# A change to a kernel

A Trainium2 kernel in Tile for eight cores. Each change is traced through the code before it is run; then its result is given, and at the end why.

## The inputs

From the reference program:

~~~python
kernel_name = 'mk_prb_d1_jaxref_r4_f2f730'
~~~

The reference program's inputs, by name, type and shape, before any split over the cores:

~~~text
L0_attn_x: bfloat16 [16, 512, 256]
L0_attn_Wq: bfloat16 [256, 256]
L0_attn_Wk: bfloat16 [256, 256]
L0_attn_Wv: bfloat16 [256, 256]
L0_attn_Wo: bfloat16 [256, 256]
L0_ffn_router_w: bfloat16 [32, 256]
L0_ffn_router_bias: bfloat16 [32]
L0_ffn_gate_w: bfloat16 [32, 128, 256]
L0_ffn_up_w: bfloat16 [32, 128, 256]
L0_ffn_down_w: bfloat16 [32, 256, 128]
L0_ffn_sgate_w: bfloat16 [512, 256]
L0_ffn_sup_w: bfloat16 [512, 256]
L0_ffn_sdown_w: bfloat16 [256, 512]
~~~

## The kernel

This version passes the check below.

~~~python
import math
from concourse import mybir, bass
from concourse.libnrt import ArmIdentity, get_dma_mask_from_physical
BF = mybir.dt.bfloat16
F32 = mybir.dt.float32
I32 = mybir.dt.int32
U32 = mybir.dt.uint32
U16 = mybir.dt.uint16
F16 = mybir.dt.float16
A = mybir.ActivationFunctionType
OP = mybir.AluOpType
AX = mybir.AxisListType
GRP = [list(range(8))]
def input_shard_spec():
    return {"L0_attn_x": (("core_a", "core_b", "hbm"), None, None)}
def kernel(tc, ins, outs):
    nc = tc.nc
    out = outs[0]
    x_d = ins["L0_attn_x"][:, :, :].rearrange("b t d -> (b t) d")
    w_d = {k: ins["L0_" + k] for k in ("attn_Wq", "attn_Wk", "attn_Wv", "attn_Wo", "ffn_router_w", "ffn_router_bias",
                                       "ffn_gate_w", "ffn_up_w", "ffn_down_w", "ffn_sgate_w", "ffn_sup_w", "ffn_sdown_w")}
    with tc.sbuf_pool(name="c", bufs=1) as cp, tc.sbuf_pool(name="w", bufs=2) as wp:
        xt = cp.tile([128, 8, 256], BF, name="xt")
        for b in range(2):
            nc.sync.dma_start(out=xt[:, 4 * b:4 * b + 4, :], in_=x_d[512 * b:512 * b + 512, :].rearrange("(j p) d -> p j d", p=128))
        def load_n(eng, name, src, c, tag=None):
            t = (wp.tile([128, c, src.shape[1]], BF, name=name, tag=tag, bufs=4) if tag else
                 cp.tile([128, c, src.shape[1]], BF, name=name))
            eng.dma_start(out=t[:], in_=src.rearrange("(c p) d -> p c d", p=128))
            return t
        rw = cp.tile([32, 256], BF, name="rw")
        nc.scalar.dma_start(out=rw[:], in_=w_d["ffn_router_w"][:, :])
        rb = cp.tile([128, 32], BF, name="rb")
        nc.scalar.dma_start(out=rb[:], in_=w_d["ffn_router_bias"][:].partition_broadcast(128))
        wkN = load_n(nc.scalar, "wkN", w_d["attn_Wk"][:, :], 2)
        wqN = load_n(nc.scalar, "wqN", w_d["attn_Wq"][:, :], 2)
        wvN = load_n(nc.scalar, "wvN", w_d["attn_Wv"][:, :], 2)
        sgN = load_n(nc.scalar, "sgN", w_d["ffn_sgate_w"][:, :], 4, "yk")
        suN = load_n(nc.scalar, "suN", w_d["ffn_sup_w"][:, :], 4, "yk")
        sdN = load_n(nc.scalar, "sdN", w_d["ffn_sdown_w"][:, :], 2, "yk")
        woN = load_n(nc.scalar, "woN", w_d["attn_Wo"][:, :], 2)
        xT = cp.tile([128, 2, 1024], BF, name="xT")
        for c in range(2):
            nc.sync.dma_start_transpose(out=xT[:, c, :], in_=x_d[:, c * 128:(c + 1) * 128])
        gT = cp.tile([128, 2, 4096], BF, name="gT")
        uT = cp.tile([128, 2, 4096], BF, name="uT")
        dT = cp.tile([128, 1, 8192], BF, name="dT")
        g_d = w_d["ffn_gate_w"][:, :, :].rearrange("e h d -> (e h) d")
        u_d = w_d["ffn_up_w"][:, :, :].rearrange("e h d -> (e h) d")
        d_d = w_d["ffn_down_w"][:, :, :].rearrange("e d h -> (e d) h")
        for o in range(4):
            for (t, src) in ((gT, g_d), (uT, u_d)):
                for c in range(2):
                    nc.sync.dma_start_transpose(out=t[:, c, 1024 * o:1024 * o + 1024], in_=src[1024 * o:1024 * o + 1024, c * 128:(c + 1) * 128])
            for c in range(2):
                r = 2048 * o + 1024 * c
                nc.sync.dma_start_transpose(out=dT[:, 0, r:r + 1024], in_=d_d[r:r + 1024, :])
        z = cp.tile([128, 128], BF, name="z")
        nc.vector.memset(z[:], 0.0)
        ident = cp.tile([128, 128], BF, name="ident")
        nc.gpsimd.affine_select(out=ident[:], in_=z[:], pattern=[[-1, 128]], compare_op=OP.not_equal, fill=1.0,
                                base=0, channel_multiplier=1)
        pi = cp.tile([128, 2], I32, name="pi")
        nc.gpsimd.iota(pi[:, 0:1], pattern=[[0, 1]], base=0, channel_multiplier=1)
        ti = wp.tile([128, 512], I32, name="ti", tag="y")
        nc.gpsimd.iota(ti[:], pattern=[[1, 512]], base=0, channel_multiplier=0)
        ones = cp.tile([128, 128], BF, name="ones")
        nc.vector.memset(ones[:], 1.0)
        cmask = cp.tile([128, 128], BF, name="cmask")
        nc.gpsimd.affine_select(out=cmask[:], in_=ones[:], pattern=[[1, 128]], compare_op=OP.is_ge, fill=0.0,
                                base=0, channel_multiplier=-1)
        onh = cp.tile([128, 128], F16, name="onh")
        nc.vector.memset(onh[:], 1.0)
        tri = cp.tile([128, 128], F16, name="tri")
        nc.gpsimd.affine_select(out=tri[:], in_=onh[:], pattern=[[1, 128]], compare_op=OP.is_gt, fill=0.0,
                                base=0, channel_multiplier=-1)
        pm = cp.tile([128, 2], I32, name="pm")
        nc.vector.tensor_scalar(out=pm[:, 0:1], in0=pi[:, 0:1], scalar1=7, scalar2=None, op0=OP.bitwise_and)
        nc.vector.tensor_scalar(out=pm[:, 1:2], in0=pi[:, 0:1], scalar1=16, scalar2=None, op0=OP.bitwise_and)
        pf = cp.tile([128, 4], F32, name="pf")
        nc.vector.tensor_scalar(out=pf[:, 0:1], in0=pm[:, 0:1], scalar1=-0.125, scalar2=None, op0=OP.mult)
        nc.vector.tensor_scalar(out=pf[:, 1:2], in0=pm[:, 1:2], scalar1=-0.25 / 16, scalar2=0.25,
                                op0=OP.mult, op1=OP.add)
        nc.vector.memset(pf[:, 2:3], 10000.0)
        ve = cp.tile([128, 8], F32, name="ve")
        mh = cp.tile([128, 4], F32, name="mh")
        nc.vector.memset(mh[:], -0.5)
        nc.gpsimd.tensor_tensor(out=pf[:, 3:4], in0=pf[:, 2:3], in1=pf[:, 0:1], op=OP.pow)
        nc.vector.tensor_scalar(out=pf[:, 3:4], in0=pf[:, 3:4], scalar1=1.0 / (2 * math.pi), scalar2=None, op0=OP.mult)
        ang = wp.tile([128, 512], F32, name="ang", tag="y")
        nc.vector.tensor_scalar(out=ang[:], in0=ti[:], scalar1=pf[:, 3:4], scalar2=pf[:, 1:2], op0=OP.mult, op1=OP.add)
        cs = cp.tile([128, 512], F32, name="cs")
        nc.vector.tensor_scalar(out=cs[:], in0=ang[:], scalar1=12582912.0, scalar2=None, op0=OP.add)
        const_last = nc.vector.scalar_tensor_tensor(out=ang[:], in0=cs[:], scalar=12582912.0, in1=ang[:], op0=OP.subtract, op1=OP.subtract)
        id2i = cp.tile([128, 16], I32, name="id2i")
        nc.gpsimd.iota(id2i[:], pattern=[[256, 4], [0, 4]], base=0, channel_multiplier=2)
        id2 = cp.tile([128, 16], F16, name="id2")
        nc.vector.tensor_copy(out=id2[:], in_=id2i[:])
        iorep = cp.tile([128, 128, 16], F16, name="iorep")
        m16a = cp.tile([128, 8], F16, name="m16a")
        m16 = cp.tile([128, 8], F16, name="m16")
        s16 = cp.tile([128, 8, 16], F16, name="s16")
        s16r = cp.tile([128, 16], F32, name="s16r")
        fold = cp.tile([128, 4, 2, 16], BF, name="fold")
        i4 = ident[:].rearrange("p (a b c) -> p a b c", a=4, b=2)
        foldm = fold[:].rearrange("p a b c -> p (a b c)")
        wqE = cp.tile([128, 2, 512], BF, name="wqE")
        wkE = cp.tile([128, 2, 512], BF, name="wkE")
        wvT = cp.tile([128, 2, 256], BF, name="wvT")
        woT = cp.tile([128, 2, 256], BF, name="woT")
        sgT = cp.tile([128, 2, 512], BF, name="sgT")
        suT = cp.tile([128, 2, 512], BF, name="suT")
        sdT = cp.tile([128, 4, 256], BF, name="sdT")
        rwT = cp.tile([128, 2, 32], BF, name="rwT")
        xn = cp.tile([128, 8, 256], BF, name="xn")
        xnT = cp.tile([128, 2, 512, 2], BF, name="xnT")
        vaug = cp.tile([128, 8, 16, 17], BF, name="vaug")
        res = xn
        acc = cp.tile([128, 8, 256], F32, name="acc")
        st = cp.tile([128, 8, 6], F32, name="st")
        mv = cp.tile([128, 8, 2], F32, name="mv")
        rstd = cp.tile([128, 8], F32, name="rstd")
        nmr = cp.tile([128, 8], F32, name="nmr")
        idx = cp.tile([128, 2, 32, 8], U16, name="idx")
        swr = cp.tile([128, 32], F32, name="swr")
        rbf = cp.tile([128, 32], F32, name="rbf")
        sli = cp.tile([128, 8, 4], I32, name="sli")
        dg = cp.tile([128, 8, 128, 4], BF, name="dg")
        with tc.psum_pool(name="pS", bufs=2) as pS, tc.psum_pool(name="pM", bufs=2) as pM, \
                tc.psum_pool(name="pY", bufs=1) as pY, tc.psum_pool(name="pO", bufs=1) as pO, tc.tile_pool(name="dr", bufs=1, space=bass.MemoryType.DRAM) as dr:
            yd = [dr.tile([4096, 256], BF, name="yd%d" % b) for b in range(2)]
            dve_last = [None]
            pool_last = [None]
            def layernorm(b):
                js = slice(4 * b, 4 * b + 4)
                for j in range(4 * b, 4 * b + 4):
                    nc.vector.bn_stats(out=st[:, j, :], in_=xt[:, j, :])
                    nc.vector.bn_aggr(out=mv[:, j, :], in_=st[:, j, :])
                nc.vector.tensor_scalar(out=ve[:, js], in0=mv[:, js, 1], scalar1=1e-5, scalar2=None, op0=OP.add)
                pool_last[0] = nc.gpsimd.tensor_tensor(out=rstd[:, js], in0=ve[:, js], in1=mh[:, 0:4], op=OP.pow)
                nc.vector.scalar_tensor_tensor(out=nmr[:, js], in0=mv[:, js, 0], scalar=-1.0, in1=rstd[:, js], op0=OP.mult, op1=OP.mult)
            def PP(b):
                return pY if b else pM
            def TG(b):
                return "y" if b else "gu"
            def normalize(b):
                for j in range(4 * b, 4 * b + 4):
                    nc.gpsimd.tensor_scalar(out=xn[:, j, :], in0=xt[:, j, :], scalar1=rstd[:, j:j + 1], scalar2=nmr[:, j:j + 1],
                                            op0=OP.mult, op1=OP.add)
                for kt in range(2):
                    pt = (pY if b else pS).tile([128, 4, 128], BF, name="pt", tag="y" if b else "s")
                    for j in range(4):
                        nc.tensor.transpose(pt[:, j, :], xn[:, 4 * b + j, kt * 128:(kt + 1) * 128], ident[:])
                    if True:
                        nc.scalar.activation(xnT[:, b, :, kt], pt[:].rearrange("p j t -> p (j t)"), A.Copy)
            def load_router():
                pt = pY.tile([128, 2, 32], BF, name="ptr", tag="y")
                for kt in range(2):
                    nc.tensor.transpose(pt[:, kt, :], rw[:, kt * 128:(kt + 1) * 128], ident[0:32, 0:32])
                nc.vector.tensor_copy(out=rwT[:], in_=pt[:])
                ps = pY.tile([128, 32], F32, name="psr", tag="y")
                for kt in range(2):
                    nc.tensor.matmul(ps[:], lhsT=ones[:], rhs=rwT[:, kt, :], start=kt == 0, stop=kt == 1)
                nc.vector.tensor_copy(out=swr[:], in_=ps[:])
                nc.vector.tensor_copy(out=rbf[:], in_=rb[:])
            def wtrans(src, nr, nk, pool, tag):
                pt = pool.tile([128, nk, nr * 128], BF, name="ptw", tag=tag)
                for k in range(nk):
                    for r in range(nr):
                        nc.tensor.transpose(pt[:, k, r * 128:r * 128 + 128], src[:, r, k * 128:k * 128 + 128], ident[:])
                return pt
            def ext(src, dst):
                pt = wtrans(src, 2, 2, pS, "s")
                v = pt[:].rearrange("p k (h i) -> p (k h) i", h=16)
                d = dst[:].rearrange("p k (h i) -> p (k h) i", h=16)
                nc.scalar.activation(d[:, :, 0:16], v[:, :, :], A.Copy)
                nc.scalar.activation(d[:, :, 16:24], v[:, :, 8:16], A.Copy, scale=-1.0)
                nc.scalar.activation(d[:, :, 24:32], v[:, :, 0:8], A.Copy)
            def wcopy(src, dst, nr, nk, pool, tag):
                pt = wtrans(src, nr, nk, pool, tag)
                nc.scalar.activation(dst[:], pt[:], A.Copy)
            def route(b):
                js = slice(4 * b, 4 * b + 4)
                def bj(t):
                    return t.unsqueeze(1).to_broadcast([128, 4, 32])
                def be(t):
                    return t.unsqueeze(2).to_broadcast([128, 4, 32])
                pr = PP(b).tile([128, 4, 32], F32, name="pr", tag=TG(b))
                for j in range(4):
                    for kt in range(2):
                        nc.tensor.matmul(pr[:, j, :], lhsT=xT[:, kt, (4 * b + j) * 128:(4 * b + j + 1) * 128], rhs=rwT[:, kt, :],
                                         start=kt == 0, stop=kt == 1)
                t1 = wp.tile([128, 4, 32], F32, name="t1")
                lg = wp.tile([128, 4, 32], F32, name="lg")
                nc.vector.tensor_tensor(out=t1[:], in0=bj(swr[:]), in1=be(nmr[:, js]), op=OP.mult)
                nc.vector.tensor_tensor(out=t1[:], in0=t1[:], in1=bj(rbf[:]), op=OP.add)
                nc.vector.tensor_tensor(out=lg[:], in0=pr[:], in1=be(rstd[:, js]), op=OP.mult)
                nc.vector.tensor_tensor(out=lg[:], in0=lg[:], in1=t1[:], op=OP.add)
                mx = wp.tile([128, 4], F32, name="mx")
                nc.vector.tensor_reduce(out=mx[:], in_=lg[:], axis=AX.X, op=OP.max)
                nc.vector.tensor_tensor(out=lg[:], in0=lg[:], in1=be(mx[:]), op=OP.subtract)
                ex = wp.tile([128, 4, 32], F32, name="ex")
                nc.scalar.activation(ex[:], lg[:], A.Exp)
                v8 = wp.tile([128, 4, 8], F32, name="v8")
                i8x = wp.tile([128, 4, 8], U32, name="i8x")
                for j in range(4):
                    nc.vector.max(out=v8[:, j, :], in_=ex[:, j, :])
                for j in range(4):
                    nc.vector.max_index(out=i8x[:, j, :], in_max=v8[:, j, :], in_values=ex[:, j, :])
                ek = wp.tile([128, 4, 4], F16, name="ek")
                nc.vector.tensor_copy(out=ek[:], in_=i8x[:, :, 0:4])
                ohe = wp.tile([128, 32, 16], F16, name="ohe")
                nc.vector.tensor_tensor(out=ohe[:], in0=iorep[:, 0:32, :],
                                        in1=ek[:].rearrange("p j k -> p (j k)").unsqueeze(1).to_broadcast([128, 32, 16]), op=OP.is_equal)
                mk2 = wp.tile([128, 32, 4, 2], F16, name="mk2")
                o4 = ohe[:].rearrange("p e (j k) -> p e j k", j=4)
                nc.vector.tensor_tensor(out=mk2[:], in0=o4[:, :, :, 0:2], in1=o4[:, :, :, 2:4], op=OP.add)
                msk = wp.tile([128, 32, 4], F16, name="msk")
                nc.vector.tensor_tensor(out=msk[:], in0=mk2[:, :, :, 0], in1=mk2[:, :, :, 1], op=OP.add)
                prk = PP(b).tile([128, 4, 32], F32, name="prk", tag=TG(b))
                for jj in range(4):
                    for j2 in range(jj + 1):
                        nc.tensor.matmul(prk[:, jj, :], lhsT=tri[:] if j2 == jj else onh[:], rhs=msk[:, :, j2],
                                         start=j2 == 0, stop=j2 == jj)
                ohid = wp.tile([128, 32, 16], F16, name="ohid")
                nc.vector.tensor_tensor(out=ohid[:], in0=ohe[:], in1=id2[:].unsqueeze(1).to_broadcast([128, 32, 16]), op=OP.mult)
                rk1 = wp.tile([128, 32, 4, 4], F16, name="rk1")
                nc.vector.tensor_tensor(out=rk1[:], in0=ohe[:].rearrange("p e (j k) -> p e j k", j=4),
                                        in1=prk[:].rearrange("p j e -> p e j").unsqueeze(3).to_broadcast([128, 32, 4, 4]), op=OP.mult)
                rk = wp.tile([128, 16], F32, name="rk")
                nc.vector.tensor_reduce(out=rk[:], in_=rk1[:].rearrange("p e j k -> p (j k) e"), axis=AX.X, op=OP.add)
                rkh = wp.tile([128, 16], F16, name="rkh")
                nc.vector.tensor_copy(out=rkh[:], in_=rk[:])
                ohc = wp.tile([128, 128, 16], F16, name="ohc", tag="hs")
                nc.vector.tensor_tensor(out=ohc[:], in0=iorep[:], in1=rkh[:].unsqueeze(1).to_broadcast([128, 128, 16]), op=OP.is_equal)
                plt = PP(b).tile([128, 32], F32, name="plt", tag=TG(b))
                for jk in range(16):
                    nc.tensor.matmul(plt[:], lhsT=ohc[:, :, jk], rhs=ohid[:, :, jk], start=jk == 0, stop=jk == 15)
                lm = wp.tile([128, 8, 32], F16, name="lm")
                nc.vector.tensor_tensor(out=lm[:], in0=plt[:].unsqueeze(1).to_broadcast([128, 8, 32]),
                                        in1=m16[:].unsqueeze(2).to_broadcast([128, 8, 32]), op=OP.mult)
                pix = PP(b).tile([128, 8, 32], F32, name="pix", tag=TG(b))
                nc.tensor.matmul(pix[:].rearrange("p a e -> p (a e)"), lhsT=s16[:].rearrange("p a c -> p (a c)"),
                                 rhs=lm[:].rearrange("p a e -> p (a e)"), start=True, stop=True)
                dve_last[0] = nc.vector.tensor_copy(out=idx[:, b].rearrange("p e a -> p a e"), in_=pix[:])
                sl = wp.tile([128, 16], F32, name="sl")
                nc.vector.scalar_tensor_tensor(out=sl[:], in0=ek[:].rearrange("p j k -> p (j k)"), scalar=128.0, in1=rk[:], op0=OP.mult, op1=OP.add)
                nc.vector.tensor_scalar(out=sli[:, js, :], in0=sl[:].rearrange("p (j k) -> p j k", j=4), scalar1=4095.0, scalar2=None, op0=OP.min)
                return ex, v8, ek, rk
            def route_tail(b, ex, v8, ek, rk):
                js = slice(4 * b, 4 * b + 4)
                zz = wp.tile([128, 4], F32, name="zz")
                nc.vector.tensor_reduce(out=zz[:], in_=ex[:], axis=AX.X, op=OP.add)
                s4 = wp.tile([128, 4], F32, name="s4")
                nc.vector.tensor_reduce(out=s4[:], in_=v8[:, :, 0:4], axis=AX.X, op=OP.add)
                nc.vector.scalar_tensor_tensor(out=s4[:], in0=zz[:], scalar=1e-12, in1=s4[:], op0=OP.mult, op1=OP.max)
                nc.vector.reciprocal(out=s4[:], in_=s4[:])
                wk = wp.tile([128, 4, 4], BF, name="wk")
                nc.vector.tensor_tensor(out=wk[:], in0=v8[:, :, 0:4], in1=s4[:].unsqueeze(2).to_broadcast([128, 4, 4]), op=OP.mult)
                for j in range(4):
                    nc.vector.tensor_tensor(out=dg[:, 4 * b + j], in0=idrep[:], in1=wk[:, j, :].unsqueeze(1).to_broadcast([128, 128, 4]), op=OP.mult)
            def vproj(b):
                pv = pS.tile([128, 4, 256], F32, name="pv", tag="s")
                for j in range(4):
                    for kt in range(2):
                        nc.tensor.matmul(pv[:, j, :], lhsT=xnT[:, b, j * 128:j * 128 + 128, kt],
                                         rhs=wvT[:, kt, :], start=kt == 0, stop=kt == 1)
                nc.scalar.activation(vaug[:, 4 * b:4 * b + 4, :, 0:16], pv[:].rearrange("p j (h i) -> p j h i", h=16), A.Copy)
            act_last = [None]
            def swiglu(o, p, n):
                th = wp.tile([128, 256], BF, name="th", bufs=3)
                act_last[0] = nc.scalar.activation(th[:, 0:n], p[:, 0, 0:n], A.Silu)
                nc.vector.tensor_tensor(out=o, in0=th[:, 0:n], in1=p[:, 1, 0:n], op=OP.mult)
            def moe_group(b, q):
                xg = wp.tile([128, 512, 2], BF, name="xg", bufs=4)
                nc.gpsimd.indirect_copy(xg[:], xnT[:, b], idx[:, b, 4 * q:4 * q + 4, :].rearrange("p e a -> p (e a)"),
                                        i_know_this_is_slow=True)
                y = wp.tile([128, 4, 256], BF, name="y")
                for e2 in range(2):
                    p = pM.tile([128, 2, 256], F32, name="gu", tag="gu")
                    for (s, w) in ((0, gT), (1, uT)):
                        for ee in range(2):
                            e4 = 2 * e2 + ee
                            e = 4 * q + e4
                            for kt in range(2):
                                nc.tensor.matmul(p[:, s, ee * 128:ee * 128 + 128], lhsT=w[:, kt, e * 128:e * 128 + 128],
                                                 rhs=xg[:, e4 * 128:e4 * 128 + 128, kt], start=kt == 0, stop=kt == 1)
                    hh = wp.tile([128, 256], BF, name="hh", bufs=3)
                    swiglu(hh[:], p, 256)
                    py = pY.tile([128, 2, 256], F32, name="py", tag="y")
                    for ee in range(2):
                        e = 4 * q + 2 * e2 + ee
                        nc.tensor.matmul(py[:, ee, :], lhsT=hh[:, ee * 128:ee * 128 + 128], rhs=dT[:, 0, e * 256:e * 256 + 256],
                                         start=True, stop=True)
                    if e2 == 0:
                        nc.scalar.activation(y[:, 0:2, :], py[:], A.Copy)
                    else:
                        nc.vector.tensor_copy(out=y[:, 2:4, :], in_=py[:])
                nc.sync.dma_start(out=yd[b][512 * q:512 * q + 512, :].rearrange("(e c) d -> c e d", e=4), in_=y[:])
            qs, ks = {}, {}
            def qk(b, g):
                gs = slice(g * 128, (g + 1) * 128)
                if b == 0:
                    pk = pM.tile([128, 512], F32, name="pk", tag="gu")[:]
                    pq = pM.tile([128, 512], F32, name="pq", tag="gu")[:]
                else:
                    p = pS.tile([128, 2, 512], F32, name="pqk", tag="s")
                    pk, pq = p[:, 0, :], p[:, 1, :]
                for (p, w) in ((pk, wkE), (pq, wqE)):
                    for kt in range(2):
                        nc.tensor.matmul(p, lhsT=w[:, kt, gs], rhs=xnT[:, b, :, kt], start=kt == 0, stop=kt == 1)
                kc = wp.tile([128, 512], BF, name="kc")
                qs[b, g] = wp.tile([128, 512], BF, name="qs", bufs=4)
                ks[b, g] = wp.tile([128, 512], BF, name="ks", bufs=4)
                nc.vector.tensor_tensor(out=kc[:], in0=pk, in1=cs[:], op=OP.mult)
                nc.vector.tensor_tensor(out=qs[b, g][:], in0=pq, in1=cs[:], op=OP.mult)
                p2 = pO.tile([128, 512], F32, name="pk2", tag="o")
                nc.tensor.matmul(p2[:], lhsT=foldm, rhs=kc[:], start=True, stop=True)
                nc.scalar.activation(ks[b, g][:], p2[:], A.Copy)
            def attn_group(b, g, osb):
                k_, q_ = ks[b, g], qs[b, g]
                E = wp.tile([128, 4, 1280], BF, name="E")
                eo = [0, 512, 1024, 896]
                def score(dst, h, j):
                    nc.tensor.matmul(dst, lhsT=k_[32 * h:32 * h + 32, 128 * j:128 * j + 128],
                                     rhs=q_[32 * h:32 * h + 32, 128 * j:512], start=True, stop=True)
                for js, n in (((0,), 512), ((1, 3), 512), ((2,), 256)):
                    for hp in range(2):
                        ps = pS.tile([128, 2, 512], F32, name="ps", tag="s")
                        o = 0
                        for j in js:
                            for h2 in range(2):
                                score(ps[:, h2, o:o + 512 - 128 * j], 2 * hp + h2, j)
                            o += 512 - 128 * j
                        act_last[0] = nc.scalar.activation(E[:, 2 * hp:2 * hp + 2, eo[js[0]]:eo[js[0]] + n], ps[:, :, 0:n], A.Exp, scale=0.25)
                for j in range(4):
                    nc.vector.tensor_tensor(out=E[:, :, eo[j]:eo[j] + 128], in0=E[:, :, eo[j]:eo[j] + 128],
                                            in1=cmask[:].unsqueeze(1).to_broadcast([128, 4, 128]), op=OP.mult)
                po = pO.tile([128, 4, 4, 17], F32, name="po", tag="o")
                for i in range(4):
                    for h in range(4):
                        for j in range(i + 1):
                            c0 = eo[j] + 128 * (i - j)
                            nc.tensor.matmul(po[:, i, h, :], lhsT=E[:, h, c0:c0 + 128],
                                             rhs=vaug[:, 4 * b + j, 4 * g + h, :], start=j == 0, stop=j == i)
                rl = wp.tile([128, 4, 4], F32, name="rl")
                nc.vector.reciprocal(out=rl[:], in_=po[:, :, :, 16])
                nc.vector.tensor_tensor(out=osb[:, :, 4 * g:4 * g + 4, :], in0=po[:, :, :, 0:16],
                                        in1=rl[:].unsqueeze(3).to_broadcast([128, 4, 4, 16]), op=OP.mult)
            def shared(b):
                hs = wp.tile([128, 4, 512], BF, name="hs")
                for c in range(4):
                    for h in range(2):
                        p = pM.tile([128, 2, 256], F32, name="gu", tag="gu")
                        for (s, w) in ((0, sgT), (1, suT)):
                            for kt in range(2):
                                nc.tensor.matmul(p[:, s, :], lhsT=w[:, kt, c * 128:c * 128 + 128],
                                                 rhs=xnT[:, b, h * 256:h * 256 + 256, kt], start=kt == 0, stop=kt == 1)
                        swiglu(hs[:, c, h * 256:h * 256 + 256], p, 256)
                return hs
            def attn_out(b, osb, hs):
                oT = wp.tile([128, 2, 512], BF, name="oT", bufs=1)
                for kt in range(2):
                    pt = pO.tile([128, 4, 128], BF, name="pt", tag="o")
                    for i in range(4):
                        nc.tensor.transpose(pt[:, i, :], osb[:, i, 8 * kt:8 * kt + 8, :], ident[:])
                    nc.vector.tensor_copy(out=oT[:, kt, :], in_=pt[:].rearrange("p j t -> p (j t)"))
                for i in range(0, 4, 2):
                    pf2 = pO.tile([128, 2, 256], F32, name="pf2", tag="o")
                    for ii in range(2):
                        ts = slice((i + ii) * 128, (i + ii) * 128 + 128)
                        for kt in range(2):
                            nc.tensor.matmul(pf2[:, ii, :], lhsT=oT[:, kt, ts], rhs=woT[:, kt, :], start=kt == 0, stop=False)
                        for c in range(4):
                            nc.tensor.matmul(pf2[:, ii, :], lhsT=hs[:, c, ts], rhs=sdT[:, c, :], start=False, stop=c == 3)
                    nc.vector.tensor_tensor(out=acc[:, 4 * b + i:4 * b + i + 2, :], in0=pf2[:], in1=xt[:, 4 * b + i:4 * b + i + 2, :], op=OP.add)
            last = [None]
            def gather(b):
                yks = []
                for i in range(4):
                    yk = wp.tile([128, 4, 256], BF, name="yk", bufs=4)
                    yks.append(yk)
                    for k in range(4):
                        last[0] = nc.gpsimd.indirect_dma_start(out=yk[:, k, :], out_offset=None, in_=yd[b][:, :],
                                                               in_offset=bass.IndirectOffsetOnAxis(ap=sli[:, 4 * b + i, k:k + 1], axis=0))
                return yks
            def combine(b, yks):
                for i in range(0, 4, 2):
                    pc = pY.tile([128, 2, 256], F32, name="pc", tag="y")
                    for ii in range(2):
                        for k in range(4):
                            nc.tensor.matmul(pc[:, ii, :], lhsT=dg[:, 4 * b + i + ii, :, k], rhs=yks[i + ii][:, k, :],
                                             start=k == 0, stop=k == 3)
                    nc.vector.tensor_tensor(out=res[:, 4 * b + i:4 * b + i + 2, :], in0=pc[:],
                                            in1=acc[:, 4 * b + i:4 * b + i + 2, :], op=OP.add)
            nc.scalar.activation(cs[:], ang[:], A.Sin, scale=-6.2831845)
            nc.vector.tensor_reduce(out=s16r[:], in_=ident[:].rearrange("p (a b) -> p b a", a=8), axis=AX.X, op=OP.add)
            nc.vector.tensor_copy(out=s16[:], in_=s16r[:].unsqueeze(1).to_broadcast([128, 8, 16]))
            for s in range(2):
                const_last = nc.vector.tensor_tensor(out=fold[:, :, s, :], in0=i4[:, :, 0, :], in1=i4[:, :, 1, :], op=OP.add)
            with tc.issue_after(const_last.ins):
                layernorm(0)
                load_router()
            with tc.issue_after(pool_last[0].ins):
                nc.gpsimd.tensor_copy(out=iorep[:], in_=ti[:, 0:128].unsqueeze(2).to_broadcast([128, 128, 16]))
                idrep = cp.tile([128, 128, 4], BF, name="idrep")
                nc.gpsimd.affine_select(out=m16a[:], in_=onh[:, 0:8], pattern=[[-16, 8]], compare_op=OP.is_ge, fill=0.0,
                                        base=0, channel_multiplier=1)
                nc.gpsimd.affine_select(out=m16[:], in_=m16a[:], pattern=[[16, 8]], compare_op=OP.is_ge, fill=0.0,
                                        base=15, channel_multiplier=-1)
                nc.gpsimd.memset(vaug[:, :, :, 16], 1.0)
            rt0 = route(0)
            idx0 = dve_last[0]
            normalize(0)
            ext(wkN, wkE)
            ext(wqN, wqE)
            wcopy(wvN, wvT, 2, 2, pS, "s")
            osb = [wp.tile([128, 4, 16, 16], BF, name="osb") for _ in range(2)]
            qk(0, 0)
            vproj(0)
            qk(0, 1)
            attn_group(0, 0, osb[0])
            with tc.issue_after(idx0.ins):
                layernorm(1)
                rt1 = route(1)
            normalize(1)
            for g in range(1, 4):
                if g < 3:
                    qk(0, g + 1)
                attn_group(0, g, osb[0])
            with tc.issue_after(act_last[0].ins):
                for q in range(8):
                    moe_group(0, q)
                wcopy(sgN, sgT, 4, 2, pO, "o")
                wcopy(suN, suT, 4, 2, pO, "o")
                wcopy(sdN, sdT, 2, 4, pO, "o")
                wcopy(woN, woT, 2, 2, pO, "o")
                hs0 = shared(0)
                for q in range(8):
                    moe_group(1, q)
                hs1 = shared(1)
            silu_last = act_last[0]
            yA = gather(0)
            yB = gather(1)
            tc.hold_ready_signals(GRP, behind=last[0].ins)
            nc.scalar.activation(idrep[:], ident[:].unsqueeze(2).to_broadcast([128, 128, 4]), A.Copy)
            vproj(1)
            qk(1, 0)
            qk(1, 1)
            with tc.issue_after(dve_last[0].ins):
                route_tail(0, *rt0)
                route_tail(1, *rt1)
            qk(1, 2)
            qk(1, 3)
            attn_out(0, osb[0], hs0)
            combine(0, yA)
            PA = {}
            for k in range(128):
                a = ArmIdentity(k, n=128)
                PA[a.logical] = a.pa
            pid = nc.sync.partition_id()
            def send(pieces):
                for arm in tc.SwitchCoreId([mybir.EngineType.Pool]):
                    r = arm.logical % 8
                    t = PA[arm.logical - r]
                    m = get_dma_mask_from_physical(arm.pa.phys, t.phys)
                    for (d, j0, n, sem) in pieces:
                        cc.remote_dma(d[:, r], res[:, j0:j0 + n, :], remote_sem=sem, pid=t.pnc,
                                      routing_id=t.rid, dma_engine_mask=m)
                    if r == 0:
                        tot = 0
                        for s in range(8):
                            tot += bin(get_dma_mask_from_physical(PA[arm.logical + s].phys, t.phys)).count("1")
                        for (d, j0, n, sem) in pieces:
                            cc.wait_inc(sem, tot, acquire=[d])
                with tc.If(pid == 0):
                    for (d, j0, n, sem) in pieces:
                        for r in range(8):
                            nc.sync.dma_start(out=out[2 * r + j0 // 4, 128 * (j0 % 4):128 * (j0 % 4 + n), :].rearrange("(j p) d -> p j d", p=128), in_=d[:, r])
            dA = gT[:].rearrange("p a b -> p (a b)").rearrange("p (r j d) -> p r j d", r=8, j=4)
            dB = uT[:].rearrange("p a b -> p (a b)").rearrange("p (r j d) -> p r j d", r=8, j=4)
            with tc.collective(replica_groups=GRP, shared_outs=[dA, dB], sems=3) as cc:
                send([(dA, 0, 4, cc.sems[0])])
                for g in range(4):
                    with tc.issue_after(silu_last.ins):
                        attn_group(1, g, osb[1])
                attn_out(1, osb[1], hs1)
                combine(1, yB)
                send([(dB[:, :, 0:2], 4, 2, cc.sems[1]), (dB[:, :, 2:4], 6, 2, cc.sems[2])])
~~~

## The check

Each version is built for the chip and then run in the instruction-level simulator with its race detector on. The run must end, and the outputs must be finite and agree with the reference within bounds. A version can fail by a data race, a semaphore race, a deadlock, NaN or inf, wrong values, a read of memory that it has not written, or a refusal by the build. The simulator fills memory that was never written with NaN and refuses most reads of bytes that still belong to an earlier tile. Tile gives a tile its slot at its first write; tiles of one tag take their slots in the order in which the code first writes them, while other ready work may be reordered; a deadlock over slots is found when the kernel is built.

## Change 1, to the kernel above

~~~diff
--- before.py
+++ after.py
@@ -90,6 +90,9 @@
         ang = wp.tile([128, 512], F32, name="ang", tag="y")
         nc.vector.tensor_scalar(out=ang[:], in0=ti[:], scalar1=pf[:, 3:4], scalar2=pf[:, 1:2], op0=OP.mult, op1=OP.add)
         cs = cp.tile([128, 512], F32, name="cs")
+        cneg = cp.tile([128, 128], F32, name="cneg")
+        nc.gpsimd.affine_select(out=cneg[:], in_=z[:], pattern=[[-1, 128]], compare_op=OP.is_ge, fill=-1e30,
+                                base=0, channel_multiplier=1)
         nc.vector.tensor_scalar(out=cs[:], in0=ang[:], scalar1=12582912.0, scalar2=None, op0=OP.add)
         const_last = nc.vector.scalar_tensor_tensor(out=ang[:], in0=cs[:], scalar=12582912.0, in1=ang[:], op0=OP.subtract, op1=OP.subtract)
         id2i = cp.tile([128, 16], I32, name="id2i")
@@ -126,10 +129,13 @@
         rbf = cp.tile([128, 32], F32, name="rbf")
         sli = cp.tile([128, 8, 4], I32, name="sli")
         dg = cp.tile([128, 8, 128, 4], BF, name="dg")
+        RL = cp.tile([128, 2, 4, 4, 4], F32, name="RL")
         with tc.psum_pool(name="pS", bufs=2) as pS, tc.psum_pool(name="pM", bufs=2) as pM, \
                 tc.psum_pool(name="pY", bufs=1) as pY, tc.psum_pool(name="pO", bufs=1) as pO, tc.tile_pool(name="dr", bufs=1, space=bass.MemoryType.DRAM) as dr:
             yd = [dr.tile([4096, 256], BF, name="yd%d" % b) for b in range(2)]
             dve_last = [None]
+            rts = {}
+            s4s = {}
             pool_last = [None]
             def layernorm(b):
                 js = slice(4 * b, 4 * b + 4)
@@ -246,6 +252,7 @@
                 sl = wp.tile([128, 16], F32, name="sl")
                 nc.vector.scalar_tensor_tensor(out=sl[:], in0=ek[:].rearrange("p j k -> p (j k)"), scalar=128.0, in1=rk[:], op0=OP.mult, op1=OP.add)
                 nc.vector.tensor_scalar(out=sli[:, js, :], in0=sl[:].rearrange("p (j k) -> p j k", j=4), scalar1=4095.0, scalar2=None, op0=OP.min)
+                rts[b] = (ex, v8, msk, rk)
                 return ex, v8, ek, rk
             def route_tail(b, ex, v8, ek, rk):
                 js = slice(4 * b, 4 * b + 4)
@@ -255,6 +262,7 @@
                 nc.vector.tensor_reduce(out=s4[:], in_=v8[:, :, 0:4], axis=AX.X, op=OP.add)
                 nc.vector.scalar_tensor_tensor(out=s4[:], in0=zz[:], scalar=1e-12, in1=s4[:], op0=OP.mult, op1=OP.max)
                 nc.vector.reciprocal(out=s4[:], in_=s4[:])
+                s4s[b] = s4
                 wk = wp.tile([128, 4, 4], BF, name="wk")
                 nc.vector.tensor_tensor(out=wk[:], in0=v8[:, :, 0:4], in1=s4[:].unsqueeze(2).to_broadcast([128, 4, 4]), op=OP.mult)
                 for j in range(4):
@@ -343,10 +351,10 @@
                             c0 = eo[j] + 128 * (i - j)
                             nc.tensor.matmul(po[:, i, h, :], lhsT=E[:, h, c0:c0 + 128],
                                              rhs=vaug[:, 4 * b + j, 4 * g + h, :], start=j == 0, stop=j == i)
-                rl = wp.tile([128, 4, 4], F32, name="rl")
-                nc.vector.reciprocal(out=rl[:], in_=po[:, :, :, 16])
+                rl = RL[:, b, g]
+                nc.vector.reciprocal(out=rl, in_=po[:, :, :, 16])
                 nc.vector.tensor_tensor(out=osb[:, :, 4 * g:4 * g + 4, :], in0=po[:, :, :, 0:16],
-                                        in1=rl[:].unsqueeze(3).to_broadcast([128, 4, 4, 16]), op=OP.mult)
+                                        in1=rl.unsqueeze(3).to_broadcast([128, 4, 4, 16]), op=OP.mult)
             def shared(b):
                 hs = wp.tile([128, 4, 512], BF, name="hs")
                 for c in range(4):
@@ -374,6 +382,80 @@
                         for c in range(4):
                             nc.tensor.matmul(pf2[:, ii, :], lhsT=hs[:, c, ts], rhs=sdT[:, c, :], start=False, stop=c == 3)
                     nc.vector.tensor_tensor(out=acc[:, 4 * b + i:4 * b + i + 2, :], in0=pf2[:], in1=xt[:, 4 * b + i:4 * b + i + 2, :], op=OP.add)
+            def guard(b):
+                rk = rts[b][3]
+                ck = wp.tile([128, 80], F32, name="ck")
+                rl = RL[:, b].rearrange("p g i h -> p (g i h)")
+                nc.vector.tensor_scalar(out=ck[:, 64:80], in0=rk[:], scalar1=127.5, scalar2=None, op0=OP.is_lt)
+                nc.vector.tensor_scalar(out=ck[:, 0:64], in0=rl, scalar1=1e-25, scalar2=None, op0=OP.is_ge)
+                nc.vector.scalar_tensor_tensor(out=ck[:, 0:64], in0=rl, scalar=1e25, in1=ck[:, 0:64], op0=OP.is_le, op1=OP.mult)
+                cn = wp.tile([128, 1], F32, name="cn")
+                nc.vector.tensor_reduce(out=cn[:], in_=ck[:], axis=AX.X, op=OP.add)
+                cb = wp.tile([128, 1], BF, name="cb")
+                nc.vector.tensor_copy(out=cb[:], in_=cn[:])
+                pg = pM.tile([1, 1], F32, name="pg", tag="gu")
+                nc.tensor.matmul(pg[:], lhsT=cb[:], rhs=ones[:, 0:1], start=True, stop=True)
+                ci = wp.tile([1, 1], I32, name="ci")
+                nc.vector.tensor_copy(out=ci[:], in_=pg[:])
+                return nc.values_load(ci[:], min_val=0, max_val=128 * 80)
+            def attn_max(b):
+                o = wp.tile([128, 4, 16, 16], BF, name="osb")
+                for g in range(4):
+                    qk(b, g)
+                    k_, q_ = ks[b, g], qs[b, g]
+                    for h in range(4):
+                        for i in range(4):
+                            n = 128 * i + 128
+                            hs = slice(32 * h, 32 * h + 32)
+                            ps = pS.tile([128, 512], F32, name="ps", tag="s")
+                            nc.tensor.matmul(ps[:, 0:n], lhsT=q_[hs, 128 * i:n], rhs=k_[hs, 0:n], start=True, stop=True)
+                            sm = wp.tile([128, 512], F32, name="sm", tag="E")
+                            if i:
+                                nc.vector.tensor_copy(out=sm[:, 0:n - 128], in_=ps[:, 0:n - 128])
+                            nc.vector.tensor_tensor(out=sm[:, n - 128:n], in0=ps[:, n - 128:n], in1=cneg[:], op=OP.add)
+                            mx = wp.tile([128, 1], F32, name="amx")
+                            nc.vector.tensor_reduce(out=mx[:], in_=sm[:, 0:n], axis=AX.X, op=OP.max)
+                            nc.vector.tensor_scalar(out=mx[:], in0=mx[:], scalar1=-0.25, scalar2=None, op0=OP.mult)
+                            P = wp.tile([128, 512], BF, name="P", tag="hh", bufs=3)
+                            nc.scalar.activation(P[:, 0:n], sm[:, 0:n], A.Exp, bias=mx[:], scale=0.25)
+                            pt = pY.tile([128, 4, 128], BF, name="pt", tag="y")
+                            for j in range(i + 1):
+                                nc.tensor.transpose(pt[:, j, :], P[:, 128 * j:128 * j + 128], ident[:])
+                            PT = wp.tile([128, 4, 128], BF, name="PT", tag="th", bufs=3)
+                            nc.vector.tensor_copy(out=PT[:, 0:i + 1, :], in_=pt[:, 0:i + 1, :])
+                            po = pO.tile([128, 17], F32, name="po", tag="o")
+                            for j in range(i + 1):
+                                nc.tensor.matmul(po[:], lhsT=PT[:, j, :], rhs=vaug[:, 4 * b + j, 4 * g + h, :], start=j == 0, stop=j == i)
+                            rl = wp.tile([128, 1], F32, name="arl")
+                            nc.vector.reciprocal(out=rl[:], in_=po[:, 16:17])
+                            nc.vector.tensor_scalar(out=o[:, i, 4 * g + h, :], in0=po[:, 0:16], scalar1=rl[:], scalar2=None, op0=OP.mult)
+                return o
+            def dense(b):
+                ex, v8, msk, rk = rts[b]
+                wd = wp.tile([128, 4, 32], F32, name="wd", tag="t1")
+                nc.vector.tensor_tensor(out=wd[:], in0=ex[:], in1=msk[:].rearrange("p e j -> p j e"), op=OP.mult)
+                nc.vector.tensor_tensor(out=wd[:], in0=wd[:], in1=s4s[b][:].unsqueeze(2).to_broadcast([128, 4, 32]), op=OP.mult)
+                for e in range(32):
+                    for h in range(2):
+                        p = pM.tile([128, 2, 256], F32, name="gu", tag="gu")
+                        for (s, w) in ((0, gT), (1, uT)):
+                            for kt in range(2):
+                                nc.tensor.matmul(p[:, s, :], lhsT=w[:, kt, e * 128:e * 128 + 128],
+                                                 rhs=xnT[:, b, h * 256:h * 256 + 256, kt], start=kt == 0, stop=kt == 1)
+                        hh = wp.tile([128, 256], BF, name="hh", tag="hh", bufs=3)
+                        swiglu(hh[:], p, 256)
+                        for ii in range(2):
+                            i = 2 * h + ii
+                            py = pY.tile([128, 256], F32, name="py", tag="y")
+                            nc.tensor.matmul(py[:], lhsT=hh[:, 128 * ii:128 * ii + 128], rhs=dT[:, 0, e * 256:e * 256 + 256], start=True, stop=True)
+                            nc.vector.scalar_tensor_tensor(out=acc[:, 4 * b + i, :], in0=py[:], scalar=wd[:, i, e:e + 1],
+                                                           in1=acc[:, 4 * b + i, :], op0=OP.mult, op1=OP.add)
+                nc.vector.tensor_copy(out=res[:, 4 * b:4 * b + 4, :], in_=acc[:, 4 * b:4 * b + 4, :])
+            def fallback(b, ok):
+                with tc.If(ok < 128 * 80):
+                    o = attn_max(b)
+                    attn_out(b, o, shared(b))
+                    dense(b)
             last = [None]
             def gather(b):
                 yks = []
@@ -477,13 +559,15 @@
                     for (d, j0, n, sem) in pieces:
                         for r in range(8):
                             nc.sync.dma_start(out=out[2 * r + j0 // 4, 128 * (j0 % 4):128 * (j0 % 4 + n), :].rearrange("(j p) d -> p j d", p=128), in_=d[:, r])
-            dA = gT[:].rearrange("p a b -> p (a b)").rearrange("p (r j d) -> p r j d", r=8, j=4)
-            dB = uT[:].rearrange("p a b -> p (a b)").rearrange("p (r j d) -> p r j d", r=8, j=4)
-            with tc.collective(replica_groups=GRP, shared_outs=[dA, dB], sems=3) as cc:
+            obuf = nc.dram_tensor("obuf", [2, 8, 4, 128, 256], BF)
+            dA, dB = [obuf[b].rearrange("r j p d -> p r j d") for b in range(2)]
+            fallback(0, guard(0))
+            with tc.collective(replica_groups=GRP, shared_outs=[obuf[:, :, :, :, :]], sems=3) as cc:
                 send([(dA, 0, 4, cc.sems[0])])
                 for g in range(4):
                     with tc.issue_after(silu_last.ins):
                         attn_group(1, g, osb[1])
                 attn_out(1, osb[1], hs1)
                 combine(1, yB)
+                fallback(1, guard(1))
                 send([(dB[:, :, 0:2], 4, 2, cc.sems[1]), (dB[:, :, 2:4], 6, 2, cc.sems[2])])
~~~

### Trace

1. The hunks, in order.
- Constants: `cneg` [128,128] F32, written by an `affine_select` on gpsimd from `z`.
- `RL` [128,2,4,4,4] F32 in pool `cp`; Python dicts `rts` and `s4s`.
- `route` keeps `(ex, v8, msk, rk)`; `route_tail` keeps `s4`.
- `attn_group`: the per-call `rl` tile becomes the view `RL[:, b, g]`.
- New `guard`: tiles `ck`, `cn`, `cb`, `ci`; `pg` on PSUM tag "gu"; a `values_load`.
- New `attn_max`: tags "osb", "gu", "kc", "qs", "ks", "s", "E", "hh", "th", "y", "o", "amx", "arl".
- New `dense`: tags "t1", "gu", "hh", "th", "y"; it updates `acc` and `res`.
- New `fallback`: a `tc.If` around attn_max, shared, attn_out and dense.
- Tail: `dA`, `dB` move from `gT`/`uT` to DRAM `obuf`; `fallback(0, guard(0))` goes before the collective, `fallback(1, guard(1))` before the last send.

2. `cneg`. With pattern [[-1,128]] and channel_multiplier 1 the value is p − c. It keeps 0 where c ≤ p and fills -1e30 where c > p. Row is query, column is key in `attn_max` (`lhsT=q_[hs, 128*i:n]`, `rhs=k_[hs, 0:n]`), so future keys are masked. Source `z` is memset earlier. SBUF only, so GpSimd may do it. Closed.

3. `RL`. Are all 64 columns of batch b written before `guard(b)` reads them? `attn_group(0, g)` runs for g = 0, then 1, 2, 3; each does `nc.vector.reciprocal(out=rl, in_=po[:, :, :, 16])` into 16 of them. `guard(0)` comes after. `attn_group(1, 0..3)` precedes `guard(1)`. Every column has its writer. The reciprocal has a single PSUM input. Closed.

4. Count in `guard`: `ck[:, 64:80]` is 16 wide and `ck[:, 0:64]` is 64, so 80 per partition. 80 is exact in BF16, and 128·80 = 10240 is exact in fp32. `pg` [1,1] is copied to I32. The `If` test `ok < 128 * 80` is false on good data. With float `rk` below 127.5 and ordinary `rl`, the branch is not taken. That matters for values, but slots inside the branch must still be allotted at build time.

5. Lifetimes of kept tiles. `ex`, `v8`, `msk`, `rk`, `s4` have bufs=2 and two calls of route or route_tail each, so no third tile of those tags exists. `wd` uses tag "t1": the two `t1` tiles of route are last read in route, so slots come free. Closed.

6. Space. Constants: gT, uT, dT are 49152 B together; xt, xT, xn, xnT 16384; acc and dg 16384; the rest brings the `cp` sum to about 115 KB. `wp`: E 2·10240, yk, hs and xg 8192 each, qs and ks 4096 each, and the rest, about 82 KB. That is about 197000 B against some 212992 usable. The growth is RL and cneg 1024 B, "hh" and "th" from 512 to 1024 B in 3 slots (3072 B), and small tiles near 1 KB. More than 5 KiB remains. PSUM: pS 2·2 banks, pM 2, pY 1, pO 1, total 8; every new PSUM tile fits its tag (`ps` 2 KiB in a 4 KiB tag, `py` 1 KiB). Closed.

7. Tag "osb", bufs=2. First writes by code order: `osb[0]` in attn_group(0,0), then `o` in fallback(0), then `osb[1]` in attn_group(1,0), then `o` in fallback(1). At the third, `osb[0]` has been read for the last time by `attn_out(0, osb[0], hs0)`, before fallback(0). No blockage from this tag.

8. Tag "hs", bufs=2. At fallback(0), `hs1` is live until attn_out(1), but `hs0` ended with the first attn_out(0). `shared(0)` gets that slot. Closed.

9. Tags "qs" and "ks", bufs=4. The lines are `qs[b, g] = wp.tile([128, 512], BF, name="qs", bufs=4)` and the same for `ks`. By hand:
- qk(0,0) to qk(0,3) take slots 0 to 3; attn_group(0,0..3) read them and release them.
- Before the tail come `qk(1, 0)`, `qk(1, 1)`, `qk(1, 2)`, `qk(1, 3)`. They take all four slots again.
- Their readers are `k_, q_ = ks[b, g], qs[b, g]` in `attn_group(1, g, osb[1])`, inside the collective, below `fallback(0, guard(0))`.
- Inside fallback(0), `attn_max(0)` calls `qk(b, g)` with b = 0, g = 0, which writes the ninth "qs" tile. It needs the slot of `qs[1,0]`; that is free only after the scores of attn_group(1,0).

10. Can attn_group(1,0) be scheduled ahead of the `If` to free it? Its scores go to `pS.tile([128, 2, 512], F32, name="ps", tag="s")`. The branch writes "s" tiles too: `attn_max` `ps`, 64 of them. They are earlier in code, and tiles of one tag are first written in code order. So the first "s" tile of attn_group(1,0) comes after the branch's last. The same holds for "E" (`sm` before `E`) and "o". The `If` is also scheduled as a unit, so no outside score can be slipped between its qk calls.

11. The cycle is then: the branch's `qs` write for (0,0) waits for the release of `qs[1,0]`; that release waits for the score matmuls of attn_group(1,0); those wait for a "s" tile whose first write follows the branch's "s" tiles; those need the branch's `qs`. "ks" gives the same ring. Does the untaken branch escape it? No: the slot is allotted when the scheduler orders the instructions, before any value of `ok` exists. Does the dict overwrite `qs[0, g]` help? It touches key (0, g) only; (1, 0..3) are still held for later reads.

12. Remaining places. fallback(1) is after every reader of qs[1, g], so its qk(1, g) calls find free slots. In `dense`, `acc` and `py` are one SBUF and one PSUM input, legal for VectorE. `obuf` is DRAM: `remote_dma` writes 8 slices by r, the leader reads `d[:, r]` after `wait_inc`; the index shapes [128, n, 256] agree with `res[:, j0:j0 + n, :]`. How the builder takes a `shared_outs` view of a plain DRAM tensor is not shown on the printed lines. `yks` of batch 1 hold four "yk" slots, and the branch takes no "yk".

13. Weighing. The four-slot rings "qs" and "ks" are full of batch 1 when the batch 0 branch asks for a fifth live tile, and the readers that would free one stand after the branch on shared tags. This is independent of data and of schedule, and is met while the kernel is built. Nothing else traced fails before it, except an unseen builder check on `obuf` or `values_load`. The forecast is a slot deadlock found at build.

Verdict before the run: it deadlocks (chance of passing: 4 in 100).

### Result

The version deadlocked.

~~~text
concourse.bass_interp.DeadlockException: Deadlock detected!
Tile qs_1938 (needed by I-1929, BassTileConditionalBlock from kernel.py::455) is waiting for a slot of tag 'qs' (without tag= or offset=, a tile's tag is its name) of pool 'w' (bufs=4); all of that tag's slots are held by qs_1770, qs_1783, qs_1820, qs_1833.
If the tiles on a line above must be live at the same time, raise bufs= for their tag or give some of them another tag.
Core 0, ins I-4451, BassTileSwitchBlock from kernel.py::545 deadlocked waiting for instruction I-4448, InstTensorCopy from kernel.py::453 to complete in instruction I-4451
Core 0, ins I-5028, BassTileConditionalBlock from kernel.py::558 deadlocked waiting for instruction I-4918, InstRemoteWaitInc from kernel.py::557 to complete in instruction I-5028
Core 0, ins I-5028, BassTileConditionalBlock from kernel.py::558 deadlocked waiting for instruction I-4849, InstRemoteWaitInc from kernel.py::557 to complete in instruction I-5028
~~~

## Trying a fix

Steps 9 to 11 found this fault. The message's `qs_1938` is the first `qs` tile of `attn_max(0)`; the holders `qs_1770`, `qs_1783`, `qs_1820`, `qs_1833` fill bufs=4 as `qs[1, 0]` to `qs[1, 3]`. One slot each of "qs" and "ks" must be free at `fallback(0, guard(0))`; deferring `qk(1, 3)` supplies both without SBUF.

~~~diff
--- before.py
+++ after.py
@@ -534,5 +534,4 @@
                 route_tail(1, *rt1)
             qk(1, 2)
-            qk(1, 3)
             attn_out(0, osb[0], hs0)
             combine(0, yA)
@@ -563,4 +562,5 @@
             dA, dB = [obuf[b].rearrange("r j p d -> p r j d") for b in range(2)]
             fallback(0, guard(0))
+            qk(1, 3)
             with tc.collective(replica_groups=GRP, shared_outs=[obuf[:, :, :, :, :]], sems=3) as cc:
                 send([(dA, 0, 4, cc.sems[0])])
~~~

Three batch 1 tiles stay live, so the branch cycles its four `qs` and `ks` tiles through the fourth slot: each is read before the next `qk`. Then `qk(1, 3)` takes that slot, ahead of `attn_group(1, 3)`. The tags "osb", "hs", "E", "s" and "o" have released tiles at the branch. No space is added. The remaining risk is a fault hidden so far, in the conditional block's scheduling or the sends into DRAM `obuf`; passing is likelier than not. Chance of passing: 72 in 100.

The patched version deadlocked.

~~~text
concourse.bass_interp.DeadlockException: Deadlock detected!
Tile qs_1925 (needed by I-1916, BassTileConditionalBlock from kernel.py::455) is waiting for a slot of tag 'qs' (without tag= or offset=, a tile's tag is its name) of pool 'w' (bufs=4); only 3 of that tag's slots are held (by qs_1770, qs_1783, qs_1820), but this control-flow block can't start until as many are free as its body uses.
If the tiles on a line above must be live at the same time, raise bufs= for their tag or give some of them another tag.
Core 0, ins I-4437, InstMatmult from kernel.py::319 deadlocked waiting for instruction I-3342, InstMatmult from kernel.py::411 to start in instruction I-4437
Core 0, ins I-4438, InstMatmult from kernel.py::319 deadlocked waiting for instruction I-4437, InstMatmult from kernel.py::319 to start in instruction I-4438
[cut]
~~~

### A second try, on top of the first

The first try named the right ring but its patch fell short: it counted one live tile at a time inside the branch. The message says that `qs_1770`, `qs_1783`, `qs_1820` hold three of four slots, and that the control-flow block cannot start until as many slots are free as its body uses. `attn_max(0)` calls `qk(b, g)` for four values of g, so the body writes four `qs` and four `ks` tiles, and one free slot is not enough. The three holders are `qs[1, 0]` to `qs[1, 2]`, whose readers in `attn_group(1, g, osb[1])` stand below `fallback(0, guard(0))`. The rest of the message is cut. The repair has to leave both rings empty at the block: every `qk(1, g)` must follow it. Raising bufs= to eight would cost 8 KiB, more than step 6 shows as surely free.

~~~diff
--- before.py
+++ after.py
@@ -528,10 +528,7 @@
             nc.scalar.activation(idrep[:], ident[:].unsqueeze(2).to_broadcast([128, 128, 4]), A.Copy)
             vproj(1)
-            qk(1, 0)
-            qk(1, 1)
             with tc.issue_after(dve_last[0].ins):
                 route_tail(0, *rt0)
                 route_tail(1, *rt1)
-            qk(1, 2)
             attn_out(0, osb[0], hs0)
             combine(0, yA)
@@ -562,4 +559,7 @@
             dA, dB = [obuf[b].rearrange("r j p d -> p r j d") for b in range(2)]
             fallback(0, guard(0))
+            qk(1, 0)
+            qk(1, 1)
+            qk(1, 2)
             qk(1, 3)
             with tc.collective(replica_groups=GRP, shared_outs=[obuf[:, :, :, :, :]], sems=3) as cc:
~~~

At `fallback(0, guard(0))` all earlier `qs` and `ks` tiles have had their last reads, so four slots of each are free. The body uses one "hs", one "osb" and one "oT" tile, and each tag has that slot free; the other tags it shares are drained. At `fallback(1, guard(1))` the readers of `qs[1, g]` are done as well. Space is unchanged. An unseen fault in the sends through `obuf` remains possible, but a pass is the likelier result. Chance of passing: 77 in 100.

The patched version passed the check.

The run confirms that with all four `qk(1, g)` calls below the block the kernel builds and passes; it was not run on a chip. The patch cures the fault; in exchange those calls can no longer be ordered beside `attn_out(0, osb[0], hs0)` and `combine(0, yA)`. The second try's "has to leave both rings empty" and "every `qk(1, g)` must follow it" are tied to the tags that the branch's tiles share here. Neither would apply if the branch's tiles had tags of their own, for which space would have to be found.

## Why change 1 failed

The two runs add one rule to steps 9 to 11. A control-flow block is ordered as a unit, and, as the message puts it for "qs" here, it can't start until as many of that tag's slots are free as its body uses. Reusing one slot in turn inside the body therefore does not suffice, which is why the first try still stopped. Slots are given out at build, so a condition that turns out false does not lift this.

In the kernel before the change the only blocks between the `qk(1, g)` calls and their readers were those of `send`, which write no "qs" or "ks" tile. The last readers of batch 0's tiles stand above the `qk(1, g)` calls, so four slots per tag sufficed.

On a chip. The build stops while the instructions are being ordered, so no program exists and nothing reaches a chip.

The trace in hindsight. The forecast was right. Steps 9 and 10 decided it, and both hold: the full four-slot rings, and the later readers locked behind tag "s". The fifth live tile of step 13 was enough to stop the build, but freeing one slot was not enough to pass: the block's need is counted before it starts.

The growth of "hh" and "th" in step 6 holds: `P` and `PT` raise their slots from 512 to 1024 B, and 512 B in 3 slots for each of two tags is 3072 B. Its totals for `cp` and `wp` are estimates.

The doubt in step 12 about `obuf` is settled as far as the check goes: the patched version keeps it. Whether that run took the `If` branch, and so tested its values, is not shown.

To carry over. When a conditional block calls a helper that allocates from a shared tag, count the slots of that tag that the whole body uses and the tiles of it that are still live where the block starts, and see whether their last readers stand after the block; the slots must be free at its start, at build, even if the branch is never taken.
